# A change to a kernel

A Trainium2 kernel in raw Bass. Each change is traced through the code before it is run; then its result is given, and at the end why.

## The inputs

The reference program's inputs, by name, type and shape:

~~~text
x: float32 [8, 128, 512]
ctx_4096: float32 [8, 128, 512]
L0_attn_Wqkv: float32 [512, 384]
L0_attn_bqkv: float32 [384]
L0_attn_Wo: float32 [128, 512]
L0_attn_bo: float32 [512]
L0_ffn_W: float32 [512, 512]
L0_ffn_b: float32 [512]
L0_ffn_A: float32 [64, 512]
L0_ffn_B: float32 [512, 64]
L0_ffn_gate_w: float32 [4, 512]
L0_ffn_gate_b: float32 [4]
L1_attn_wq: float32 [512, 4096]
L1_attn_wk: float32 [512, 1024]
L1_attn_wv: float32 [512, 1024]
L1_attn_wo: float32 [4096, 512]
L1_xattn_Wq: float32 [512, 4096]
L1_xattn_bq: float32 [4096]
L1_xattn_Wkv: float32 [512, 2048]
L1_xattn_bkv: float32 [2048]
L1_xattn_Wo: float32 [4096, 512]
L1_xattn_bo: float32 [512]
L1_ffn_gate_w: float32 [8, 512]
L1_ffn_lora_A: float32 [8, 64, 512]
L1_ffn_lora_B: float32 [8, 512, 64]
~~~

## The kernel

This version passes the check below. Parts that the changes do not touch are left out, as marked.

~~~python
from contextlib import ExitStack
import concourse.bass as bass
from concourse import mybir
F32 = mybir.dt.float32
F32R = mybir.dt.float32r
U32 = mybir.dt.uint32
ALU = mybir.AluOpType
ACT = mybir.ActivationFunctionType
AX = mybir.AxisListType
P = 128
B = 8
D = 512
NC = D // P
TOK = B * P
HALF = TOK // 2
HB = B // 2
HD = 128
GROUPS = 8
REP = 4
TILES = 2 + REP
WT = TILES * D
WO = NC * D
NT, NO = WT // D, WO // D
RING = 5
K_TILE, V_TILE = 0, NT - 1
L0_K, L0_Q, L0_V, L0_RANKS, L0_OUT, L0_B = range(NT)
SLOT_ATTN, SLOT_XATTN, SLOT_MOE = 1, 1 + GROUPS, 1 + 2 * GROUPS
SLOTS = SLOT_MOE + 1
XH, XD = 8, 16
# ... lines 30 to 38 left out
def build(nc, x_in, ctx_in, w_tile, w_out, biases, consts, rows, out):
    with ExitStack() as stack:
        def sb(name, shape, dt=F32):
            return stack.enter_context(nc.sbuf_tensor(name, shape, dt))
        def sem(name):
            return stack.enter_context(nc.semaphore(name))
        x = sb("x", [P, B, D])
        xTh, xTl = sb("xTh", [P, NC, TOK], F32R), sb("xTl", [P, NC, TOK], F32R)
        cTh, cTl = sb("cTh", [P, NC, TOK], F32R), sb("cTl", [P, NC, TOK], F32R)
# ... lines 48 to 55 left out
        prob = sb("prob", [P, 2, D])
        sm = sb("sm", [P, 2, D])
        m1, m2 = sb("m1", [P, 2, D]), sb("m2", [P, 2, D])
        PTh, PTl = sb("PTh", [P, D], F32R), sb("PTl", [P, D], F32R)
        OTh, OTl = sb("OTh", [P, D], F32R), sb("OTl", [P, D], F32R)
        kvm = sb("kvm", [P, B, P + XH])
# ... lines 62 to 72 left out
        rden = sb("rden", [P, 2, NC, XH])
# ... lines 74 to 79 left out
        ps = stack.enter_context(nc.psum_tensor("ps", [P, 8, D], F32))
        pA = [ps[:, 0, :], ps[:, 1, :]]
        pS = [ps[:, 2, :], ps[:, 3, :]]
        pT = [ps[:, 4, :], ps[:, 5, :]]
        pO, pY = ps[:, 6, :], ps[:, 7, :]
        ident = cst[:, C_ID:C_ID + P]
        cosT = cst[:, C_COS:C_COS + P].unsqueeze(1).to_broadcast([P, HB, P])
        causal = cst[:, C_CAUSAL:C_CAUSAL + P].unsqueeze(1).to_broadcast([P, REP, P])
# ... lines 88 to 97 left out
        c_kv, c_rs, c_kvm = (sem("c_" + n) for n in ("kv", "rs", "kvm"))
# ... lines 99 to 108 left out
        def load_tile_chunk(sp, s, k):
            sp.dma_start(raw[:, (k + NO) % RING, :], w_tile[bass.ds(s, 1), k].rearrange("a p n -> p (a n)"))\
                .then_inc(raw_in[(k + NO) % RING], 16)
        def load_out_chunk(sp, s, k):
            sp.dma_start(raw[:, k, :], w_out[bass.ds(s, 1), k].rearrange("a p n -> p (a n)")).then_inc(raw_in[k], 16)
        def load_out_part(sp, s):
            for k in range(NO):
                sp.wait_ge(t_lo, s * NT + k + 2)
                load_out_chunk(sp, s, k)
        def load_next_tile_part(sp, s):
            for k in range(NT):
                if k == 0:
                    sp.wait_ge(t_lo, s * NT + NT)
                elif k < NT - 1:
                    sp.wait_ge(o_lo, s * NO + k)
# ... lines 124 to 126 left out
        def split_tile_hi(act, s, k, used=None):
            p = (k + NO) % RING
            act.wait_ge(raw_in[p], s * 32 + (32 if k == NT - 1 else 16))
            if used is not None:
                act.wait_ge(*used)
            act.activation(wth[:, k * D:(k + 1) * D], raw[:, p, :], ACT.Copy).then_inc(t_hi, 1)
        def split_tile_lo(pool, s, k):
            c = slice(k * D, (k + 1) * D)
            pool.wait_ge(t_hi, s * NT + k + 1)
            pool.tensor_tensor(wtl[:, c], raw[:, (k + NO) % RING, :], wth[:, c].bitcast(F32), ALU.subtract)\
                .then_inc(t_lo, 1)
        def split_out_hi(act, s, k):
            act.wait_ge(raw_in[k], s * 32 + 32)
            if k == 0 and not (isinstance(s, int) and s == 0):
                act.wait_ge(o_used, s)
            act.activation(woh[:, k * D:(k + 1) * D], raw[:, k, :], ACT.Copy).then_inc(o_hi, 1)
        def split_out_lo(eng, s, k):
            c = slice(k * D, (k + 1) * D)
            eng.wait_ge(o_hi, s * NO + k + 1)
            eng.tensor_tensor(wol[:, c], raw[:, k, :], woh[:, c].bitcast(F32), ALU.subtract).then_inc(o_lo, 1)
        def mm3(pe, o, wh, wl, xh, xl, first, last, before=None):
            mm = pe.matmul(o, wl, xh, start=first, stop=False)
            if before is not None:
                mm.then_inc(before, 1)
# ... lines 151 to 154 left out
        def tile_product(pe, o, t, half, src_h, src_l, before=None):
            cols = slice(half * HALF, (half + 1) * HALF)
            for c in range(NC):
                mm = mm3(pe, o, wt_tile(wth, c, t), wt_tile(wtl, c, t), src_h[:, c, cols], src_l[:, c, cols],
                         c == 0, c == NC - 1, before if c == 0 else None)
            return mm
        def turn_bank(k, b):
            return (pS if k in (attn.k, xattn.k) and b >= HB else pA)[b % 2]
        def turn_pe(pe, k, b):
# ... lines 164 to 169 left out
            for c in range(NC):
                t = pe.transpose(turn_bank(k, b)[:, c * P:(c + 1) * P], x[:, b, c * P:(c + 1) * P], ident)
            t.then_inc(xt_turned, 1)
        def turn_act(act, k, b):
            act.wait_ge(xt_turned, TURNS[k] + b + 1)
            act.activation(xTh[:, :, b * P:(b + 1) * P], four(turn_bank(k, b)), ACT.Copy).then_inc(xt_hi, 1)
# ... lines 176 to 184 left out
        def norm_stats(dve, k, b, summed=None):
# ... lines 186 to 190 left out
            if b % HB == HB - 1:
                h = slice(b - HB + 1, b + 1)
                dve.wait_ge(mv_ready, NORMS[k] + b + 1)
                if k < 2:
                    dve.tensor_scalar(shift[:, h], mv[:, h, 0], -1.0, None, ALU.mult)
                dve.tensor_scalar(vare[:, h], mv[:, h, 1], EPS, None, ALU.add).then_inc(var_ready, 1)
        def norm_pow(pool, k, half):
            h = slice(half * HB, (half + 1) * HB)
            pool.wait_ge(var_ready, HALVES[k] + half + 1)
            pool.tensor_tensor(rstd[:, h], vare[:, h], cst[:, C_POW:C_POW + HB], ALU.pow).then_inc(rstd_ready, 1)
        def norm_shift(pool, k, half):
            h = slice(half * HB, (half + 1) * HB)
            pool.wait_ge(rstd_ready, HALVES[k] + half + 1)
            pool.tensor_tensor(shift[:, h], shift[:, h], rstd[:, h], ALU.mult).then_inc(shift_ready, 1)
        def norm_apply_act(act, k, half):
            act.wait_ge(shift_ready, HALVES[k] + half + 1)
            for b in range(half * HB, (half + 1) * HB):
                act.activation(x[:, b, :], x[:, b, :], ACT.Identity, bias=shift[:, b:b + 1], scale=rstd[:, b:b + 1])\
                    .then_inc(normed, 1)
        def norm_apply(dve, k, half):
            dve.wait_ge(rstd_ready, HALVES[k] + half + 1)
            for b in range(half * HB, (half + 1) * HB):
                dve.tensor_scalar(x[:, b, :], x[:, b, :], mv[:, b, 0:1], rstd[:, b:b + 1], ALU.subtract, ALU.mult)\
                    .then_inc(normed, 1)
        class Softmax:
            def __init__(self, name):
                self.scores = sem(name + "_scores")
                self.masked = sem(name + "_masked") if name == "ga" else None
                self.max = sem(name + "_max")
                self.bias = sem(name + "_bias")
                self.exp = sem(name + "_exp")
                self.recip = sem(name + "_recip")
                self.prob = sem(name + "_prob")
        def soft_max(dve, sf, u, n, mask, s_free=None):
            dve.wait_ge(sf.scores, u + 1)
            src = four(pS[n])
            if mask:
                dve.tensor_tensor(four(sm[:, n, :]), src, causal, ALU.add).then_inc(sf.masked, 1)
                dve.wait_ge(sf.masked, u + 1)
                src = four(sm[:, n, :])
            dve.tensor_reduce(nmax[:, n, :], src, AX.X, ALU.max, negate=True).then_inc(sf.max, 1)
            dve.wait_ge(sf.max, u + 1)
            dve.tensor_scalar(nbias[:, n, :], nmax[:, n, :], SCALE, None, ALU.mult).then_inc(sf.bias, 1)
        def soft_exp(act, sf, u, n, mask):
            act.wait_ge(sf.bias, u + 1)
            for h in range(4):
                src = (sm[:, n, :] if mask else pS[n])[:, h * P:(h + 1) * P]
                a = act.activation(prob[:, n, h * P:(h + 1) * P], src, ACT.Exp, bias=nbias[:, n, h:h + 1],
                                   scale=SCALE, accum_out=esum[:, n, h:h + 1])
            a.then_inc(sf.exp, 1)
        def soft_recip(dve, sf, u, n):
            dve.wait_ge(sf.exp, u + 1)
            dve.reciprocal(rsum[:, n, :], esum[:, n, :]).then_inc(sf.recip, 1)
        def soft_norm(pool, sf, u, n):
            pool.wait_ge(sf.recip, u + 1)
            pool.tensor_tensor(four(prob[:, n, :]), four(prob[:, n, :]),
                               rsum[:, n, :].unsqueeze(2).to_broadcast([P, 4, P]), ALU.mult).then_inc(sf.prob, 1)
        l0 = Softmax("l0")
        a_ready, a_free = sem("l0_tile_ready"), sem("l0_tile_copied")
        l0_vturned, l0_vcopied = sem("l0_vturned"), sem("l0_vcopied")
        l0_pturned, l0_pcopied = sem("l0_pturned"), sem("l0_pcopied")
        l0_o, l0_ohi, l0_olo, l0_y = sem("l0_o"), sem("l0_ohi"), sem("l0_olo"), sem("l0_y")
        L0_TILES = [(t, half) for half in range(2) for t in (L0_K, L0_Q, L0_V)]
        def l0_bank(j):
            return pY if j < 3 else pA[j % 2]
        def l0_dst(t, half):
# ... lines 257 to 263 stand in the diff
        e_gate, e_gcopied, e_gturned = sem("e_gate"), sem("e_gcopied"), sem("e_gturned")
        e_up, e_diff, e_exp, e_hw = (sem("e_" + n) for n in ("up", "diff", "exp", "hw"))
        GATE_BANK = [pT[0], pA[0]]
        e_step = sem("e_step")
        e_scale = sem("e_scale")
        e_turned, e_hi, e_lo, e_y = (sem("e_" + n) for n in ("turned", "hi", "lo", "y"))
        def narrow_product(pe, bank, half, w0, n):
            xc = slice(half * HALF, (half + 1) * HALF)
            for c in range(NC):
                w = slice(w0 + c * P, w0 + c * P + n)
                mm = mm3(pe, bank[0:n, :], wth[:, w], wtl[:, w], xTh[:, c, xc], xTl[:, c, xc], c == 0, c == NC - 1)
            return mm
        def narrow_turn(pe, bank, half, n):
            for j in range(HB):
                t = pe.transpose(bank[:, j * P:j * P + n], prob[0:n, half, j * P:(j + 1) * P], ident[0:n, 0:n])
            return t
        def narrow_copy(act, bank, half, n):
            return act.activation(prob[0:n, half, :], bank[0:n, :], ACT.Copy)
        def cast4(ap, n):
            return ap.unsqueeze(2).to_broadcast([P, HB, n])
        def of_all(c, n):
            return cst[:, c:c + n].unsqueeze(1).to_broadcast([P, HB, n])
        def halves_of(bufs, half, rows=P):
            return bufs[2 * half][0:rows, :], bufs[2 * half + 1][0:rows, :]
        down_bufs = [PTh, PTl, OTh, OTl]
        def e_gates(pe, half):
            pe.wait_ge(xt_lo, TURNS[5] + (half + 1) * HB)
            if half == 0:
                pe.wait_ge(t_lo, SLOTS * NT)
            narrow_product(pe, GATE_BANK[half], half, NC * D, NE).then_inc(e_gate, 1)
        def e_gates_turn(pe, half):
            pe.wait_ge(e_gcopied, half + 1)
            narrow_turn(pe, GATE_BANK[half], half, NE).then_inc(e_gturned, 1)
        def e_gates_copy(act, half):
            act.wait_ge(e_gate, half + 1)
            narrow_copy(act, GATE_BANK[half], half, NE).then_inc(e_gcopied, 1)
        def e_hidden(pe, b):
            pe.wait_ge(xt_lo, TURNS[5] + b + 1)
            if b >= 2:
                pe.wait_ge(e_hw, b - 1)
            xc = slice(b * P, (b + 1) * P)
            for c in range(NC):
                w = slice(c * D, (c + 1) * D)
                mm = mm3(pe, pS[b % 2], xTh[:, c, xc], xTl[:, c, xc], wth[:, w], wtl[:, w], c == 0, c == NC - 1,
                         o_used if b == 1 and c == 0 else None)
            mm.then_inc(e_up, 1)
        def e_exps(act, half):
            act.wait_ge(e_diff, half + 1)
            act.activation(logit[:, :, :], logit[:, :, :], ACT.Exp).then_inc(e_exp, 1)
        def e_choose(dve, half):
            s0 = 14 * half
            lg = logit[:, :, :]
            bank = GATE_BANK[half].rearrange("p (j n) -> p j n", j=HB)[:, :, 0:NE]
            def first_best(n, src, one_hot, top, index):
# ... lines 318 to 321 left out
                dve.scalar_tensor_tensor(below[:, :, :], below[:, :, :], float(NE), of_all(C_IOTA, NE),
                                         ALU.mult, ALU.add).then_inc(e_step, 1)
# ... lines 324 to 334 left out
            dve.scalar_tensor_tensor(second[:, :, :], first[:, :, :], -4.0, lg, ALU.mult, ALU.add)\
# ... lines 336 to 341 left out
            dve.reciprocal(best[:, 5, :], best[:, 5, :]).then_inc(e_scale, 1)
            dve.tensor_tensor(lg, lg, first[:, :, :], ALU.mult).then_inc(e_scale, 1)
            dve.wait_ge(e_scale, 3 * half + 2)
            dve.tensor_tensor(weight[:, half, :, :], lg, cast4(best[:, 5, :], NE), ALU.mult).then_inc(e_scale, 1)
# ... lines 346 to 358 left out
        attn = Grouped("ga", SLOT_ATTN, 3, False)
# ... lines 360 to 395 left out
        def g_pe(pe, g, i, last, nxt):
# ... lines 397 to 417 left out
            def turn_p(b):
                pe.wait_ge(sf.prob, i * B + b + 1)
                turn(use(b), prob[:, b % 2, :])
            def scores(b):
# ... lines 422 to 425 left out
                for h in range(REP):
                    mm = pe.matmul(pS[b % 2][:, h * P:(h + 1) * P], qT[:, h, b * P:(b + 1) * P],
                                   KT[:, b * P:(b + 1) * P], start=True, stop=True)
                    if b == 0 and h == 0:
                        mm.then_inc(o_used, 1)
                mm.then_inc(sf.scores, 1)
# ... lines 432 to 435 left out
            def project(b):
                if b == 0:
                    pe.wait_ge(o_lo, i * NO + (g.slot + 1) * NO)
                pe.wait_ge(g.o_lo, i * B + b + 1)
                pe.wait_ge(g.y_added, i * B + b + 1)
                for h in range(REP):
                    c = slice(h * P, (h + 1) * P)
                    w = slice(h * D, (h + 1) * D)
                    mm = mm3(pe, pY, OTh[:, c], OTl[:, c], woh[:, w], wol[:, w], h == 0, h == REP - 1)
                mm.then_inc(g.y, 1)
# ... lines 446 to 454 left out
            for b in range(1, B):
# ... lines 456 to 465 left out
                elif not last:
# ... lines 467 to 479 left out
            elif g.cross:
# ... lines 481 to 486 left out
        def act_evacuate(act, g, t, half, bank, n, bias=None):
# ... lines 488 to 490 left out
            else:
                act.activation(tile_dst(t, half), bank, ACT.Copy).then_inc(g.vt, 1)
# ... lines 493 to 502 left out
        def g_act(act, g, i, last, nxt):
# ... lines 504 to 511 left out
            def split_high(n, o):
                act.wait_ge(g.turned, i * NU + n + 1)
                act.activation(o, four(pT[n % 2]), ACT.Copy).then_inc(g.t_hi, 1)
            def split_v(half):
                split_high(V1_USE if half else 0, Vh[:, half * HB:(half + 1) * HB, :])
            def exps(b):
# ... lines 518 to 521 left out
                for h in range(REP):
                    c = slice(h * P, (h + 1) * P)
                    src = pS[n][:, c] if g.cross else sm[:, n, c]
                    a = act.activation(prob[:, n, c], src, ACT.Exp, bias=nbias[:, n, h:h + 1],
                                       scale=SCALE, accum_out=esum[:, n, h:h + 1])
                a.then_inc(sf.exp, 1)
            def next_tile(k):
                split_tile_hi(act, i + (g.slot + 1), k, (g.tile_ready, i * TILES_OF + (NT + k + 1)))
            def out_chunks(ks):
                for k in ks:
                    split_out_hi(act, i + g.slot, k)
# ... lines 533 to 542 left out
            for b in range(B):
# ... lines 544 to 561 left out
                act.activation(OTh[:, :], pO, ACT.Copy).then_inc(g.o_hi, 1)
# ... lines 563 to 568 left out
        def dve_rope(dve, g, bank, ready, r, added_before):
# ... lines 570 to 573 left out
            dve.tensor_tensor(four(m1[:, n, :]), four(bank), cosT, ALU.mult)
            for a in range(2):
                s, d = slice((1 - a) * 64, (2 - a) * 64), slice(a * 64, a * 64 + 64)
                sn = cst[s, C_SIN:C_SIN + P].unsqueeze(1).to_broadcast([64, HB, P])
                op = dve.tensor_tensor(four(m2[d, n, :]), four(bank[s, :]), sn, ALU.mult)
# ... lines 579 to 583 left out
        def g_dve(dve, g, i, last, nxt):
# ... lines 585 to 608 left out
            def maxima(b):
# ... lines 610 to 618 left out
                dve.tensor_scalar(nbias[:, n, :], nmax[:, n, :], SCALE, None, ALU.mult).then_inc(sf.bias, 1)
            def recip(b):
                dve.wait_ge(sf.exp, i * B + b + 1)
                dve.reciprocal(rsum[:, b % 2, :], esum[:, b % 2, :]).then_inc(sf.recip, 1)
            def out_chunks(ks):
                for k in ks:
                    split_out_lo(dve, i + g.slot, k)
# ... lines 626 to 665 left out
        def pool_rope(pool, g, t, half, r, value):
            pool.wait_ge(g.rope_m, value)
            pool.tensor_tensor(tile_dst(t, half), m1[:, r % 2, :], m2[:, r % 2, :], ALU.add).then_inc(g.tile_done, 1)
# ... lines 669 to 672 left out
        def g_pool(pool, g, i, last, nxt):
# ... lines 674 to 678 left out
            def norm(b):
                n = b % 2
                pool.wait_ge(sf.recip, i * B + b + 1)
                pool.tensor_tensor(four(prob[:, n, :]), four(prob[:, n, :]),
                                   rsum[:, n, :].unsqueeze(2).to_broadcast([P, 4, P]), ALU.mult).then_inc(sf.prob, 1)
# ... lines 684 to 689 left out
            for b in range(1, B):
# ... lines 691 to 696 left out
                if last and b == HB:
                    norm_pow(pool, g.k, 0)
            if last:
                norm_pow(pool, g.k, 1)
# ... lines 701 to 729 left out
        def _(pe):
            pe.wait_ge(const_in, 16)
            def ctx_turn(b):
# ... lines 733 to 736 left out
                for c in range(NC):
                    cc = slice(c * P, (c + 1) * P)
                    pe.transpose(pT[b % 2][:, cc], prob[:, b % 2, cc], ident)
                    t = pe.transpose(pS[b % 2][:, cc], ctx_raw[:, b, cc], ident)
                t.then_inc(c_turned, 1)
            def ctx_kv(b):
# ... lines 743 to 746 left out
                for c in range(NC):
                    cc = slice(c * P, (c + 1) * P)
                    mm = pe.matmul(pO[:, 0:P], sm[:, b % 2, cc], m1[:, b % 2, cc], start=(c == 0), stop=(c == NC - 1))
                mm.then_inc(c_kv, 1)
# ... lines 751 to 757 left out
            def l0_scores(half):
# ... lines 759 to 761 left out
                for j in range(HB):
                    b = half * HB + j
                    mm = pe.matmul(pS[half][:, j * P:(j + 1) * P], qT[:, 0, b * P:(b + 1) * P],
                                   KT[:, b * P:(b + 1) * P], start=True, stop=True)
                mm.then_inc(l0.scores, 1)
# ... lines 767 to 769 left out
                    t = pe.transpose(pT[half][:, j * P:(j + 1) * P], VT[:, half, j * P:(j + 1) * P], ident)
                t.then_inc(l0_vturned, 1)
            def l0_pturn(half):
                pe.wait_ge(l0.prob, half + 1)
                pe.wait_ge(l0_vcopied, half + 1)
                for j in range(HB):
                    t = pe.transpose(pT[half][:, j * P:(j + 1) * P], prob[:, half, j * P:(j + 1) * P], ident)
                t.then_inc(l0_pturned, 1)
            def l0_values(half):
                pe.wait_ge(l0_pcopied, half + 1)
                if half:
                    pe.wait_ge(l0_olo, half)
                for j in range(HB):
                    c = slice(j * P, (j + 1) * P)
                    mm = pe.matmul(pO[:, c], m1[:, half, c], sm[:, half, c], start=True, stop=True)
                mm.then_inc(l0_o, 1)
            def l0_project(half, j):
                b = half * HB + j
                c, w = slice(j * P, (j + 1) * P), slice(L0_OUT * D, (L0_OUT + 1) * D)
                pe.wait_ge(l0_olo, half + 1)
                if b == 0:
                    pe.wait_ge(t_lo, L0_OUT + 1)
                    pe.wait_ge(a_free, 2 * 3)
                if b >= 2:
                    pe.wait_ge(added, ADDS[0] + b - 1)
                mm3(pe, pA[b % 2], OTh[:, c], OTl[:, c], wth[:, w], wtl[:, w], True, True).then_inc(l0_y, 1)
            for b in range(B):
                turn_pe(pe, 0, b)
                ctx_turn(b)
                if b:
                    ctx_kv(b - 1)
                if b >= 5:
                    l0_tile(b - 5)
            ctx_kv(B - 1)
            l0_tile(3)
            l0_scores(0)
            l0_vturn(0)
            l0_tile(4)
            l0_pturn(0)
            l0_tile(5)
            l0_values(0)
            l0_scores(1)
            l0_vturn(1)
            l0_project(0, 0)
            l0_project(0, 1)
            l0_project(0, 2)
            l0_pturn(1)
            l0_project(0, 3)
            l0_values(1)
            for j in range(HB):
                l0_project(1, j)
# ... lines 821 to 846 stand in the diff
            UP = [pS[0], pS[1], pO, pY]
            pe.wait_ge(t_lo, NT)
            pe.wait_ge(o_lo, NO)
            def f_ranks(half):
                pe.wait_ge(xt_lo, TURNS[2] + (half + 1) * HB)
                narrow_product(pe, pT[half], half, L0_RANKS * D, LR + NE0).then_inc(f_ah, 1)
            def f_ranks_turn(half):
                pe.wait_ge(f_acopied, half + 1)
                narrow_turn(pe, pT[half], half, LR + NE0).then_inc(f_aturned, 1)
            def f_up(b):
                pe.wait_ge(xt_lo, TURNS[2] + b + 1)
                if b >= 4:
                    pe.wait_ge(added, ADDS[2] + b - 3)
                xc = slice(b * P, (b + 1) * P)
                for c in range(NC):
                    w = slice(c * D, (c + 1) * D)
                    mm3(pe, UP[b % 4], xTh[:, c, xc], xTl[:, c, xc], woh[:, w], wol[:, w], c == 0, False)
            def f_turn(half):
                pe.wait_ge(f_hm, half + 1)
                for j in range(HB):
                    t = pe.transpose(pT[half][0:LR, j * P:(j + 1) * P], m1[:, half, j * LR:(j + 1) * LR], ident)
                t.then_inc(f_turned, 1)
            def f_down(b):
                pe.wait_ge(f_lo, b // HB + 1)
                c, w = slice((b % HB) * P, (b % HB + 1) * P), slice(L0_B * D, (L0_B + 1) * D)
                th, tl = halves_of(down_bufs, b // HB, LR)
                mm3(pe, UP[b % 4], th[:, c], tl[:, c], wth[0:LR, w], wtl[0:LR, w], False, True).then_inc(f_y, 1)
            f_ranks(0)
            f_up(0)
            f_ranks_turn(0)
            f_up(1)
            for b in range(HB, B):
                turn_pe(pe, 2, b)
            for b in range(B):
                if b % HB == 0:
                    f_turn(b // HB)
                if b < B - 2:
                    f_up(b + 2)
                if b == 0:
                    f_ranks(1)
                if b == 1:
                    f_ranks_turn(1)
                if b >= B - 2:
                    for c in (0, 1) if b == B - 2 else (2, 3):
                        turn_pe(pe, attn.k, c)
                f_down(b)
            pe_rest(pe, attn, range(NT))
            grouped(pe, g_pe, attn, (xattn.k, xattn))
            grouped(pe, g_pe, xattn, (5, None))
            def e_turn(b):
# ... lines 897 to 899 left out
                for c in range(NC):
                    t = pe.transpose(pT[b % 2][:, c * P:(c + 1) * P], m1[:, b % 2, c * P:(c + 1) * P], ident)
                t.then_inc(e_turned, 1)
            def e_down(b):
# ... lines 904 to 907 left out
                for c in range(NC):
                    cc, w = slice(c * P, (c + 1) * P), slice(c * D, (c + 1) * D)
                    mm = mm3(pe, ps[:, 6 + b % 2, :], th[:, cc], tl[:, cc], woh[:, w], wol[:, w], c == 0, c == NC - 1)
                mm.then_inc(e_y, 1)
# ... lines 912 to 920 left out
            for b in range(B):
# ... lines 922 to 929 left out
                if b == 0:
                    pe.wait_ge(o_lo, SLOTS * NO)
                e_down(b)
        @block.scalar
        def _(act):
            def ctx_exp(b):
                act.wait_ge(c_max, b + 1)
                if b >= 2:
                    act.wait_ge(c_turned, b - 1)
                act.activation(prob[:, b % 2, :], ctx_raw[:, b, :], ACT.Exp, bias=cmax[:, b:b + 1],
                               accum_out=csum[:, b:b + 1]).then_inc(c_exp, 1)
            def l0_evacuate(j):
                t, half = L0_TILES[j]
                act.wait_ge(a_ready, j + 1)
                act.activation(l0_dst(t, half), l0_bank(j), ACT.Identity, bias=tbias[:, t:t + 1]).then_inc(a_free, 1)
            def l0_vcopy(half):
                act.wait_ge(l0_vturned, half + 1)
                act.activation(m1[:, half, :], pT[half], ACT.Copy).then_inc(l0_vcopied, 1)
            def l0_pcopy(half):
                act.wait_ge(l0_pturned, half + 1)
                act.activation(sm[:, half, :], pT[half], ACT.Copy).then_inc(l0_pcopied, 1)
            def l0_out(half):
                act.wait_ge(l0_o, half + 1)
                if half:
                    act.wait_ge(l0_y, HB)
                act.activation(OTh[:, :], pO, ACT.Copy).then_inc(l0_ohi, 1)
            ctx_exp(0)
            for b in range(B):
                turn_act(act, 0, b)
                if b < B - 1:
                    ctx_exp(b + 1)
                act.wait_ge(c_turned, b + 1)
                act.activation(cTh[:, :, b * P:(b + 1) * P], four(pS[b % 2]), ACT.Copy).then_inc(c_act, 1)
                if b >= 2:
                    act.wait_ge(c_kv, b - 1)
                act.activation(sm[:, b % 2, :], pT[b % 2], ACT.Copy).then_inc(c_keys, 1)
                if b < NT - 1:
                    split_tile_hi(act, 0, b)
                if b == 5:
                    act.wait_ge(bias_in, 16)
                if b >= 5:
                    l0_evacuate(b - 5)
            l0_evacuate(3)
            soft_exp(act, l0, 0, 0, False)
            l0_vcopy(0)
            l0_evacuate(4)
            l0_pcopy(0)
            l0_evacuate(5)
            l0_out(0)
            soft_exp(act, l0, 1, 1, False)
            l0_vcopy(1)
            split_tile_hi(act, 0, NT - 1)
            split_out_hi(act, 0, 0)
            l0_pcopy(1)
# ... lines 984 to 1002 stand in the diff
            for b in range(HB):
                turn_act(act, 2, b)
            norm_apply_act(act, 1, 1)
            f_ranks_copy(0)
            for b in range(HB, B):
                turn_act(act, 2, b)
            def f_split(half):
                act.wait_ge(f_turned, half + 1)
                act.activation(halves_of(down_bufs, half, LR)[0], pT[half][0:LR, :], ACT.Copy).then_inc(f_hi, 1)
            f_split(0)
            f_ranks_copy(1)
            for k in range(L0_RANKS, NT - 1):
                split_tile_hi(act, SLOT_ATTN, k, (f_ah, 2))
            f_split(1)
            act.wait_ge(res_ready, BIASES[2] + B)
            act.dma_start(row[:, 0:D], rows[R_BO5:R_BO5 + D].partition_broadcast(P)).then_inc(row_in, 16)
            for b in range(HB):
                turn_act(act, attn.k, b)
            split_tile_hi(act, SLOT_ATTN, NT - 1, (f_y, B))
            act_rest(act, attn, range(NT))
            grouped(act, g_act, attn, (xattn.k, xattn))
            grouped(act, g_act, xattn, (5, None))
            for k in range(NO):
                split_out_hi(act, SLOT_MOE, k)
            turn_act(act, 5, 4)
            turn_act(act, 5, 5)
            for b in range(B):
                if b == 1:
                    turn_act(act, 5, 6)
                    turn_act(act, 5, 7)
                act.wait_ge(e_turned, b + 1)
                act.activation(halves_of(down_bufs, b % 2)[0], pT[b % 2], ACT.Copy).then_inc(e_hi, 1)
                if b == 1:
                    e_gates_copy(act, 1)
                if b == 2:
                    e_exps(act, 1)
        @block.vector
        def _(dve):
            dve.wait_ge(const_in, 16)
            for b in range(B):
                op = dve.tensor_copy(kvm[:, b, P:P + XH], cst[:, C_GROUP:C_GROUP + XH])
            op.then_inc(c_set, 1)
            def ctx_max(b):
                dve.wait_ge(ctx_loaded[b], 16)
                dve.tensor_reduce(cmax[:, b:b + 1], ctx_raw[:, b, :], AX.X, ALU.max, negate=True).then_inc(c_max, 1)
            def ctx_kvm(b):
                dve.wait_ge(c_exp, b + 1)
                dve.reciprocal(crs[:, b:b + 1], csum[:, b:b + 1]).then_inc(c_rs, 1)
                dve.wait_ge(c_rs, b + 1)
                dve.wait_ge(c_kv, b + 1)
                dve.scalar_tensor_tensor(kvm[:, b, 0:P], pO[:, 0:P], crs[:, b:b + 1], cst[:, C_BLOCK:C_BLOCK + P],
                                         ALU.mult, ALU.mult).then_inc(c_kvm, 1)
            def l0_out_low(half):
                dve.wait_ge(l0_ohi, half + 1)
                dve.tensor_tensor(OTl[:, :], pO, OTh[:, :].bitcast(F32), ALU.subtract).then_inc(l0_olo, 1)
            def l0_add(b):
                dve.wait_ge(l0_y, b + 1)
                dve.wait_ge(res_ready, BIASES[0] + b + 1)
                dve.tensor_tensor(x[:, b, :], pA[b % 2], x[:, b, :], ALU.add).then_inc(added, 1)
                norm_stats(dve, 0, b)
            ctx_max(0)
            ctx_max(1)
            for b in range(B):
                if b < B - 2:
                    ctx_max(b + 2)
                turn_dve(dve, 0, b)
                dve.wait_ge(c_act, b + 1)
                dve.tensor_tensor(cTl[:, :, b * P:(b + 1) * P], four(pS[b % 2]),
                                  cTh[:, :, b * P:(b + 1) * P].bitcast(F32), ALU.subtract).then_inc(c_low, 1)
                if b:
                    ctx_kvm(b - 1)
            ctx_kvm(B - 1)
            soft_max(dve, l0, 0, 0, False)
            soft_recip(dve, l0, 0, 0)
            l0_out_low(0)
            soft_max(dve, l0, 1, 1, False)
            l0_add(0)
            soft_recip(dve, l0, 1, 1)
            for b in range(1, HB):
                l0_add(b)
# ... lines 1083 to 1106 stand in the diff
                dve.wait_ge(x2_turned, b + 1)
                dve.tensor_tensor(x[:, b, :], ps[:, 6 + b % 2, :], x[:, b, :], ALU.add).then_inc(added, 1)
                norm_stats(dve, 1, b)
            dve.wait_ge(row_in, 32)
            def f_choose(half):
                s0 = 6 * half
                four_seqs = pT[half].rearrange("p (j n) -> p j n", j=HB)
                lg, bl = logit[:, :, 0:NE0], below[:, :, 0:NE0]
                top, index = best[:, 0, :], best[:, 1, :]
                dve.wait_ge(f_aturned, half + 1)
                dve.tensor_tensor(lg, four_seqs[:, :, LR:LR + NE0],
                                  row[:, D:D + NE0].unsqueeze(1).to_broadcast([P, HB, NE0]), ALU.add)\
                    .then_inc(f_step, 1)
                dve.wait_ge(f_step, s0 + 1)
                dve.tensor_reduce(top, lg, AX.X, ALU.max).then_inc(f_step, 1)
                dve.wait_ge(f_step, s0 + 2)
                dve.tensor_tensor(bl, lg, cast4(top, NE0), ALU.is_lt).then_inc(f_step, 1)
                dve.wait_ge(f_step, s0 + 3)
                dve.scalar_tensor_tensor(bl, bl, float(NE), of_all(C_IOTA, NE0), ALU.mult, ALU.add).then_inc(f_step, 1)
                dve.wait_ge(f_step, s0 + 4)
                dve.tensor_reduce(index, bl, AX.X, ALU.min).then_inc(f_step, 1)
                dve.wait_ge(f_step, s0 + 5)
                dve.tensor_tensor(keep[:, :, :], of_all(C_SEG, LR), cast4(index, LR), ALU.is_le).then_inc(f_step, 1)
                dve.wait_ge(f_step, s0 + 6)
                dve.tensor_tensor(m1[:, half, 0:HB * LR].rearrange("p (j r) -> p j r", j=HB), keep[:, :, :],
                                  four_seqs[:, :, 0:LR], ALU.mult).then_inc(f_hm, 1)
            f_choose(0)
            for b in range(HB, B):
                turn_dve(dve, 2, b)
            for b in range(B):
                if b % HB == 0:
                    dve.wait_ge(f_hi, b // HB + 1)
                    th, tl = halves_of(down_bufs, b // HB, LR)
                    dve.tensor_tensor(tl, pT[b // HB][0:LR, :], th.bitcast(F32), ALU.subtract).then_inc(f_lo, 1)
                if b == 1:
                    f_choose(1)
                if b >= B - 2:
                    for c in (0, 1) if b == B - 2 else (2, 3):
                        turn_dve(dve, attn.k, c)
                dve.wait_ge(f_y, b + 1)
                dve.wait_ge(res_ready, BIASES[2] + b + 1)
                dve.tensor_tensor(x[:, b, :], [pS[0], pS[1], pO, pY][b % 4], x[:, b, :], ALU.add).then_inc(added, 1)
                norm_stats(dve, 2, b)
                if b == 4:
                    norm_apply(dve, 2, 0)
            dve_first(dve, attn, range(2))
            norm_apply(dve, 2, 1)
            for k in range(2, NT):
                dve_first(dve, attn, [k])
                for b in TURNS_AFTER.get(k, ()):
                    turn_dve(dve, attn.k, b)
# ... lines 1158 to 1161 left out
            def e_weigh(b):
# ... lines 1163 to 1165 left out
                if b >= 2:
                    dve.wait_ge(e_turned, b - 1)
                dve.tensor_tensor(m1[:, b % 2, :].rearrange("p (e r) -> p e r", e=NE),
                                  pS[b % 2].rearrange("p (e r) -> p e r", e=NE),
                                  weight[:, b // HB, b % HB, :].unsqueeze(2).to_broadcast([P, NE, D // NE]),
                                  ALU.mult).then_inc(e_hw, 1)
            def e_split(b):
                dve.wait_ge(e_hi, b + 1)
                th, tl = halves_of(down_bufs, b % 2)
                dve.tensor_tensor(tl, pT[b % 2], th.bitcast(F32), ALU.subtract).then_inc(e_lo, 1)
            norm_apply(dve, xattn.k, 1)
            e_weigh(0)
            turn_dve(dve, 5, 4)
            turn_dve(dve, 5, 5)
            e_split(0)
            turn_dve(dve, 5, 6)
            turn_dve(dve, 5, 7)
            e_weigh(1)
            for b in range(B):
                if b < B - 2:
                    e_weigh(b + 2)
                if b < B - 1:
                    e_split(b + 1)
                dve.wait_ge(e_y, b + 1)
                dve.tensor_tensor(x[:, b, :], ps[:, 6 + b % 2, :], x[:, b, :], ALU.add).then_inc(added, 1)
                norm_stats(dve, 5, b)
                if b == 1:
                    e_choose(dve, 1)
                if b == B - 2:
                    norm_apply(dve, 5, 0)
            norm_apply(dve, 5, 1)
        @block.gpsimd
        def _(pool):
            pool.wait_ge(const_in, 16)
            for b in range(B):
                bc = slice(b * P, (b + 1) * P)
                pool.wait_ge(c_low, b + 1)
                if b >= 2:
                    pool.wait_ge(c_kv, b - 1)
                pool.tensor_tensor(four(m1[:, b % 2, :]), cTh[:, :, bc].bitcast(F32), cTl[:, :, bc].bitcast(F32), ALU.add)\
                    .then_inc(c_copied, 1)
                if b < NT - 1:
                    split_tile_lo(pool, 0, b)
            for b in range(HB):
                residual_bias(pool, 0, b, 2)
            soft_norm(pool, l0, 0, 0)
            for b in range(HB, B):
                residual_bias(pool, 0, b, 2)
            soft_norm(pool, l0, 1, 1)
            split_tile_lo(pool, 0, NT - 1)
# ... lines 1216 to 1229 stand in the diff
                residual_bias(pool, 2, b, 3)
            for k in range(L0_RANKS, NT - 1):
                split_tile_lo(pool, SLOT_ATTN, k)
            norm_pow(pool, 2, 0)
            norm_pow(pool, 2, 1)
            split_tile_lo(pool, SLOT_ATTN, NT - 1)
            pool_first(pool, attn, range(NT))
            grouped(pool, g_pool, attn, (xattn.k, xattn))
            for b in range(B):
                residual_bias(pool, xattn.k, b, 4)
            grouped(pool, g_pool, xattn, (5, None))
            for k in range(NO):
                split_out_lo(pool, SLOT_MOE, k)
            norm_pow(pool, 5, 0)
            norm_pow(pool, 5, 1)
def constants():
    import numpy as np
    c = np.zeros((P, CONSTS), np.float32)
    c[:, C_ID:C_ID + P] = np.eye(P)
    inv = 1.0 / 500000.0 ** (np.arange(0, HD, 2, dtype=np.float64) / HD)
    wavelen = 2.0 * np.pi / inv
    smooth = (1024 / wavelen - 1.0) / (4.0 - 1.0)
    scaled = np.where(wavelen > 1024 / 1.0, inv / 8.0, inv)
    mid = (wavelen <= 1024 / 1.0) & (wavelen >= 1024 / 4.0)
    scaled = np.where(mid, (1 - smooth) * inv / 8.0 + smooth * inv, scaled).astype(np.float32)
    emb = np.arange(P, dtype=np.float32)[:, None] * scaled[None, :]
    cos, sin = np.cos(emb).T, np.sin(emb).T
    c[:, C_COS:C_COS + P] = np.concatenate([cos, cos])
    c[:, C_SIN:C_SIN + P] = np.concatenate([sin, -sin])
    c[:, C_CAUSAL:C_CAUSAL + P] = np.where(np.tril(np.ones((P, P))) > 0, 0.0, NEG)
    head = np.arange(P) // XD
    c[:, C_BLOCK:C_BLOCK + P] = head[:, None] == head[None, :]
    c[:, C_GROUP:C_GROUP + XH] = head[:, None] == np.arange(XH)[None, :]
    c[:, C_SEG:C_SEG + LR] = np.searchsorted([8, 16, 32, 64], np.arange(LR), side="right")
    c[:, C_IOTA:C_IOTA + NE] = np.arange(NE)
    c[:, C_POW:C_POW + 8] = -0.5
    return c
def chunks(w):
    return w.reshape(-1, P, w.shape[1]).transpose(1, 0, 2)
def layout(a):
    import numpy as np
    wt = np.zeros((SLOTS, NT, P, D), np.float32)
    wo = np.zeros((SLOTS, NO, P, D), np.float32)
    bias = np.zeros((P, SLOTS, 8), np.float32)
    def tile(s, t, w):
        wt[s, t] = chunks(w).reshape(P, D)
    def columns(w, n):
        return w[:, n * P:(n + 1) * P]
    for t, n in ((L0_K, 1), (L0_V, 2), (L0_Q, 0)):
        tile(0, t, columns(a["L0_attn_Wqkv"], n))
        bias[:, 0, t] = a["L0_attn_bqkv"][n * P:(n + 1) * P]
    wt[0, L0_OUT] = a["L0_attn_Wo"]
    ranks = wt[0, L0_RANKS].reshape(P, NC, P)
# ... lines 1283 to 1285 left out
    wo[0] = a["L0_ffn_W"].T.reshape(NO, P, D)
    for g in range(GROUPS):
        s = SLOT_ATTN + g
# ... lines 1289 to 1292 left out
        wo[s] = a["L1_attn_wo"][g * D:(g + 1) * D].reshape(NO, P, D)
# ... lines 1294 to 1301 left out
        wo[s] = a["L1_xattn_Wo"][g * D:(g + 1) * D].reshape(NO, P, D)
    s = SLOT_MOE
    wt[s, :NC] = a["L1_ffn_lora_A"].reshape(D, D).T.reshape(NC, P, D)
    wt[s, NC].reshape(P, NC, P)[:, :, :NE] = chunks(a["L1_ffn_gate_w"].T)
    wo[s] = a["L1_ffn_lora_B"].transpose(0, 2, 1).reshape(NO, P, D)
# ... lines 1307 to 1324 left out
~~~

## The check

Each version is built for the chip and then run in the instruction-level simulator with its race detector on. The run must end, and the outputs must be finite and agree with the reference within bounds. A version can fail by a data race, a semaphore race, a deadlock, NaN or inf, wrong values, a read of memory that it has not written, or a refusal by the build. The simulator fills memory that was never written with NaN and refuses most reads of bytes that still belong to an earlier tile.

## Change 1, to the kernel above

~~~diff
--- before.py
+++ after.py
@@ -257,7 +257,12 @@
             c = slice(half * HALF, (half + 1) * HALF)
             return {L0_K: KT[:, c], L0_V: VT[:, half, :], L0_Q: qT[:, 0, c]}[t]
         x2_exp, x2_num, x2_rden = sem("x2_exp"), sem("x2_num"), sem("x2_rden")
-        x2_mul, x2_turned = sem("x2_mul"), sem("x2_turned")
+        x2_copied, x2_mul, x2_turned = sem("x2_copied"), sem("x2_mul"), sem("x2_turned")
+        def x2_banks(b):
+            pair = 2 + 2 * (b % 2)
+            return ps[:, pair:pair + 2, 0:2 * (P + XH)].rearrange("p k (c w) -> p k c w", c=2)
+        def by_chunk(buf, b):
+            return buf[:, b % 2].rearrange("p (k c) w -> p k c w", k=2)
         f_ah, f_acopied, f_aturned, f_hm = (sem("f_" + n) for n in ("ah", "acopied", "aturned", "hm"))
         f_step = sem("f_step")
         f_turned, f_hi, f_lo, f_y = (sem("f_" + n) for n in ("turned", "hi", "lo", "y"))
@@ -821,26 +826,27 @@
             def x2_product(b):
                 pe.wait_ge(x2_exp, b + 1)
                 if b >= 2:
-                    pe.wait_ge(x2_mul, 2 * (b - 1))
-                pair = 2 + 2 * (b % 2)
+                    pe.wait_ge(x2_copied, b - 1)
+                    pe.wait_ge(x2_rden, b - 1)
                 for c in range(NC):
-                    o = ps[:, pair + c // 2, (c % 2) * (P + XH):(c % 2 + 1) * (P + XH)]
-                    mm = pe.matmul(o, prob[:, b % 2, c * P:(c + 1) * P], kvm[:, b, :], start=True, stop=True)
+                    mm = pe.matmul(x2_banks(b)[:, c // 2, c % 2, :], prob[:, b % 2, c * P:(c + 1) * P], kvm[:, b, :], start=True, stop=True)
                 mm.then_inc(x2_num, 1)
             def x2_turn(b):
-                pe.wait_ge(x2_mul, 2 * (b + 1))
+                pe.wait_ge(x2_mul, b + 1)
                 if b >= 2:
                     pe.wait_ge(added, ADDS[1] + b - 1)
                 for c in range(NC):
                     t = pe.transpose(ps[:, 6 + b % 2, c * P:(c + 1) * P], m2[:, b % 2, c * P:(c + 1) * P], ident)
                 t.then_inc(x2_turned, 1)
-            for b in range(B):
-                x2_product(b)
-                if b == B - 1:
+            x2_product(0)
+            x2_product(1)
+            for b in range(B - 1):
+                if b < B - 2:
+                    x2_product(b + 2)
+                if b == B - 2:
                     turn_pe(pe, 2, 0)
                     turn_pe(pe, 2, 1)
-                if b:
-                    x2_turn(b - 1)
+                x2_turn(b)
             turn_pe(pe, 2, 2)
             turn_pe(pe, 2, 3)
             x2_turn(B - 1)
@@ -984,19 +990,30 @@
             l0_out(1)
             act.wait_ge(res_ready, BIASES[0] + B)
             act.dma_start(row[:, 0:D], rows[R_B1:R_B1 + D].partition_broadcast(P)).then_inc(row_in, 16)
-            norm_apply_act(act, 0, 0)
-            for b in range(B):
-                if b == HB:
-                    norm_apply_act(act, 0, 1)
+            def x2_exps(b):
                 act.wait_ge(normed, NORMS[0] + b + 1)
                 if b >= 2:
                     act.wait_ge(x2_num, b - 1)
                 act.activation(prob[:, b % 2, :], x[:, b, :], ACT.Exp).then_inc(x2_exp, 1)
-                if 1 <= b < NO:
-                    split_out_hi(act, 0, b)
-                elif HB <= b < HB + L0_RANKS:
-                    split_tile_hi(act, SLOT_ATTN, b - HB, (l0_y, B))
-            norm_apply_act(act, 1, 0)
+            norm_apply_act(act, 0, 0)
+            x2_exps(0)
+            x2_exps(1)
+            for b in range(B):
+                if b == 2:
+                    norm_apply_act(act, 0, 1)
+                if b < B - 2:
+                    x2_exps(b + 2)
+                act.wait_ge(x2_num, b + 1)
+                if b >= 2:
+                    act.wait_ge(x2_mul, b - 1)
+                act.activation(m1[:, b % 2, :].rearrange("p (k c w) -> p k c w", k=2, c=2), x2_banks(b)[:, :, :, 0:P],
+                               ACT.Copy).then_inc(x2_copied, 1)
+                if b < NO - 1:
+                    split_out_hi(act, 0, b + 1)
+                elif b < NO - 1 + L0_RANKS:
+                    split_tile_hi(act, SLOT_ATTN, b - (NO - 1), (l0_y, B))
+                if b == 6:
+                    norm_apply_act(act, 1, 0)
             def f_ranks_copy(half):
                 act.wait_ge(f_ah, half + 1)
                 narrow_copy(act, pT[half], half, LR + NE0).then_inc(f_acopied, 1)
@@ -1083,24 +1100,16 @@
             l0_out_low(1)
             for b in range(HB, B):
                 l0_add(b)
-            def x2_divide(b):
-                pair = 2 + 2 * (b % 2)
-                dve.wait_ge(x2_num, b + 1)
-                both = ps[:, pair:pair + 2, 0:2 * (P + XH)].rearrange("p k (c w) -> p k c w", c=2)
-                dve.reciprocal(rden[:, b % 2, :, :].rearrange("p (k c) g -> p k c g", k=2), both[:, :, :, P:P + XH])\
-                    .then_inc(x2_rden, 1)
-                dve.wait_ge(x2_rden, b + 1)
-                if b >= 2:
-                    dve.wait_ge(x2_turned, b - 1)
-                for k in range(2):
-                    o = m2[:, b % 2, 2 * k * P:2 * (k + 1) * P].rearrange("p (c g e) -> p c g e", c=2, g=XH)
-                    i0 = both[:, k, :, 0:P].rearrange("p c (g e) -> p c g e", g=XH)
-                    r = rden[:, b % 2, 2 * k:2 * k + 2, :].unsqueeze(3).to_broadcast([P, 2, XH, XD])
-                    dve.tensor_tensor(o, i0, r, ALU.mult).then_inc(x2_mul, 1)
-            x2_divide(0)
-            for b in range(B):
-                if b < B - 1:
-                    x2_divide(b + 1)
+            def x2_recip(b):
+                dve.wait_ge(x2_copied, b + 1)
+                if b >= 2:
+                    dve.wait_ge(x2_mul, b - 1)
+                dve.reciprocal(by_chunk(rden, b), x2_banks(b)[:, :, :, P:P + XH]).then_inc(x2_rden, 1)
+            x2_recip(0)
+            x2_recip(1)
+            for b in range(B):
+                if b < B - 2:
+                    x2_recip(b + 2)
                 if b >= B - 2:
                     for c in (0, 1) if b == B - 2 else (2, 3):
                         turn_dve(dve, 2, c)
@@ -1216,14 +1225,26 @@
             split_out_lo(pool, 0, 0)
             norm_pow(pool, 0, 0)
             norm_shift(pool, 0, 0)
-            for k in range(1, NO):
-                split_out_lo(pool, 0, k)
+            def x2_weigh(b):
+                pool.wait_ge(x2_copied, b + 1)
+                pool.wait_ge(x2_rden, b + 1)
+                if b >= 2:
+                    pool.wait_ge(x2_turned, b - 1)
+                pool.tensor_tensor(m2[:, b % 2, :].rearrange("p (g e) -> p g e", e=XD),
+                                   m1[:, b % 2, :].rearrange("p (g e) -> p g e", e=XD),
+                                   rden[:, b % 2].rearrange("p c g -> p (c g)").unsqueeze(2).to_broadcast([P, NC * XH, XD]),
+                                   ALU.mult).then_inc(x2_mul, 1)
             norm_pow(pool, 0, 1)
             norm_shift(pool, 0, 1)
+            for b in range(B):
+                x2_weigh(b)
+                if b < NO - 1:
+                    split_out_lo(pool, 0, b + 1)
+                if b == HB:
+                    norm_pow(pool, 1, 0)
+                    norm_shift(pool, 1, 0)
             for k in range(L0_RANKS):
                 split_tile_lo(pool, SLOT_ATTN, k)
-            norm_pow(pool, 1, 0)
-            norm_shift(pool, 1, 0)
             norm_pow(pool, 1, 1)
             norm_shift(pool, 1, 1)
             for b in range(B):
~~~

### Trace

1. The diff, hunk by hunk.
- Names: adds the semaphore `x2_copied`, plus the views `x2_banks(b)` (banks 2,3 or 4,5, 272 columns each) and `by_chunk`.
- PE: `x2_product` now waits on `x2_copied` and `x2_rden`; `x2_turn` waits for `x2_mul` at `b + 1`; products run two ahead of turns.
- ACT: `x2_exps` runs two ahead, a new PSUM to `m1` copy appears, and the norm applies and weight splits move.
- DVE: `x2_divide` becomes `x2_recip`, writing `rden` only.
- Pool: new `x2_weigh` (`m1` times `rden` into `m2`); `split_out_lo` 1 to 3 and the norm-1 half-0 pow and shift move into its loop.

2. Shapes and legality. `ps[:, pair:pair+2, 0:272]` with `c=2` gives [128,2,2,136], and `[:, c // 2, c % 2, :]` is 136 columns at offset 0 or 136 of bank pair+c//2, the old address. One matmul stays in one bank.
The ACT input `[:, :, :, 0:P]` is [128,2,2,128] and its output view of `m1` has the same shape; element (k,c,w) lands at (2k+c)*128+w. `rden[:, b % 2]` is [4,8], flattened to 32 and broadcast over 16. Group g of the 32-by-16 view of `m1` is chunk g//8, head g%8, matching `rden`.
Pool touches only `m1`, `rden` and `m2`, all SBUF, so the Trainium skill's rule that GpSimd cannot reach PSUM is met. ACT and DVE read PSUM as fp32.

3. First trips of the pipeline. ACT: `norm_apply_act(act, 0, 0)`, exps 0 and 1. PE: product 0 at `x2_exp` 1, product 1 at 2. ACT b=0: exps(2) needs `x2_num` 1, then copy 0 gives `x2_copied` 1. DVE `x2_recip(0)` waits for 1 and gives `x2_rden` 1. PE b=0: product 2 needs `x2_exp` 3, `x2_copied` 1, `x2_rden` 1; all are produced without product 2. Pool `x2_weigh(0)` gives `x2_mul` 1, and `x2_turn(0)` follows.
ACT b=1: exps(3) needs `x2_num` 2, copy 1. DVE recip(1) runs before its loop. The start moves.

4. Does Pool's `norm_pow(pool, 0, 1)` before weigh(0) block? It waits for the second half's variance, produced by `l0_add(7)` on DVE ahead of recip(0). That add needs `l0_project(1, 3)`, before `x2_product(0)` on PE, and residual biases issued earlier on Pool. No link returns to x2. ACT needs the result at b=2 in `norm_apply_act(act, 0, 1)`, before exps(4), the first to need `normed` for b=4.

5. Middle trip, b=3. ACT: exps(5) needs `x2_num` 4, from product 3 (PE b=1, needing `x2_copied` 2 and `x2_rden` 2). Copy 3 needs `x2_mul` 2, from weigh(1).
DVE b=3: recip(5) needs `x2_copied` 6, which is ACT b=5. That needs `x2_num` 6 (product 5, at PE b=3 before turn 3, requiring copied and rden 4) and `x2_mul` 4. Weigh(3) needs `x2_rden` 4 (DVE b=1) and `x2_turned` 2. Turn(2) on PE needs `added` for b=0, from DVE b=0. No cycle.

6. Does the norm at Pool `b == HB` wedge? After weigh(4), `norm_pow(pool, 1, 0)` waits for stats of b=3. DVE reaches them after recip(5) and `x2_turned` 4; turn(3) needs `x2_mul` 4 and `added` for b=1. Recip(5) needs mul 4 only, and ACT copy 5 needs mul 4 only. Pool has issued five multiplies by then, so the wait is satisfied.
ACT b=6 first needs `x2_num` 7 and `x2_mul` 5, then waits for this shift after copying 6. Product 6 (PE b=4) precedes turn(4) and needs `x2_copied` and `x2_rden` 5, both available.

7. Last trips. PE b=6: `turn_pe(pe, 2, 0)` and 1 use `pA`, since `attn.k` is the third argument 3 in its constructor and so differs from 2. They concern x normalised by ACT b=6, which step 6 shows is reached; the helper's own waits are left out. Turn(6) needs weigh(6), which needs recip(6) at DVE b=4 and `x2_turned` 5.
ACT b=7 needs `x2_num` 8 (product 7, PE b=5) and `x2_mul` 6, then leaves its loop for `turn_act(act, 2, 0)`. DVE b=6 can therefore do the low halves, which lets PE pass turns 2 and 3 and reach `x2_turn(7)`. DVE's wait for `x2_turned` 8 comes after its own turns 2 and 3. It closes.

8. Weight splits. ACT b=0,1,2 split out chunks 1,2,3; b=3,4,5 split tiles 0,1,2, as `L0_RANKS` is 3. Pool issues `split_out_lo` 1,2,3 after weigh 0,1,2. `split_out_lo(1)` needs `o_hi` 2, at the end of ACT b=0.
Tile 0's load waits for `t_lo` 6, all first-slot splits; tiles 1 and 2 wait for `o_lo` 1 and 2. Pool reaches `o_lo` 2 after weigh(0), which ACT b=3 does not gate. The Pool tile-low splits follow the whole loop and need `t_hi` from ACT b=3 to 5. Is the final norm half held behind them? They are ready before ACT asks for that half, so no.

9. Data hazards in SBUF.
- `m1`: ACT copy b overwrites slot b%2 after `x2_mul` reaches b-1, weigh(b-2) complete. Earlier, PE read `m1` in `l0_values`; copy 0 follows `x2_num` 1 and ACT waited for `l0_o` 2 in `l0_out(1)`. Later, `f_choose` writes it from DVE after `x2_turned` 8, which implies all eight multiplies.
- `rden`: recip(b) has the same `x2_mul` b-1 guard; weigh(b) waits for `x2_rden` b+1.
- `m2`: weigh(b) waits for `x2_turned` b-1; turn(b) waits for `x2_mul` b+1.
- `prob`: exps(b) waits for `x2_num` b-1.
Every added read has its full slot written first: 512 columns of `m1` and 32 of `rden`.

10. PSUM banks. Copy and reciprocal now both read the same pair from two engines; the Trainium skill counts read against read in one bank and quadrant as a collision. `dve.wait_ge(x2_copied, b + 1)` puts recip strictly after the copy. Could product b+2 overwrite before recip has read? `pe.wait_ge(x2_rden, b - 1)` covers it, alongside the copied wait.
After the loop, `f_ranks(0)` takes bank 4 and `f_up(0)` bank 2; PE has by then passed `x2_mul` 8, implying both reads of every pair. Banks 6 and 7 keep the `added` guard; for b=0,1 `x2_mul` descends from a DVE reciprocal after `l0_out_low(1)`.

11. Norm state. `shift` and `vare` half 0 are rewritten by stats(1,3). ACT's applies of norm 0 precede its exps, and the chain exp, num, copied, mul, turned, add reaches DVE. `rstd` half 0, rewritten by `norm_pow(pool, 1, 0)`, follows `var_ready` at the end of that chain. Half 1 is read at ACT b=2, and its rewrite waits for adds up to b=7.
`normed` has ACT as its only source here, in order 0/0, 0/1, 1/0, 1/1. `x2_mul`, `x2_copied` and `x2_rden` each have one incrementing engine and monotone waits, so no wait can be met by a foreign increment.

12. Weighing. No cycle, unguarded reuse or shape mismatch appears. The riskiest new access is the DVE reciprocal on the banks ACT copies; `dve.wait_ge(x2_copied, b + 1)` and PE's `x2_rden` wait close it on both sides. What remains uncertain is in the left-out helper lines, such as those of `turn_pe` and `norm_stats`. The forecast is a pass.

Verdict before the run: it passes the check (chance of passing: 88 in 100).

### Result

The version passed the check.

## Why change 1 passed

A near version failed with a data race:

~~~text
PsumBankConflict: PSUM bank conflict (core 0): DVE READ(ps) and the earlier Activation READ(ps) both use PSUM bank 2, partitions 0-31, and nothing orders them: the earlier instruction is Activation instruction #68 and engine DVE is only synchronized with Activation instructions through #65.
Prior Instruction I-3212 : ACT Activation wait:S[x2_num]>=1 out=[dt.float32@m1_set:[[1024, 128], [1, 512]]] in=[dt.float32@ps_set+1024:[[4096, 128], [512, 2], [136, 2], [1, 128]], 0, 1, 0] func=ActivationFunctionType.Copy  update:S[x2_copied]++1
[cut]
~~~

From that version to this one:

~~~diff
--- before.py
+++ after.py
@@ -1102,5 +1102,5 @@
                 l0_add(b)
             def x2_recip(b):
-                dve.wait_ge(x2_num, b + 1)
+                dve.wait_ge(x2_copied, b + 1)
                 if b >= 2:
                     dve.wait_ge(x2_mul, b - 1)
~~~

The easiest place to break is the pair of PSUM banks that now has two readers. In the passing kernel only DVE read it: `x2_divide` took both the denominators and the numerators. The change lets ACT copy `x2_banks(b)[:, :, :, 0:P]` into `m1` while DVE takes the reciprocal of columns `P:P + XH` of the same banks.

The columns are disjoint, but that does not help. The PSUM skill page counts read against read by two engines in one bank and quadrant as a collision, and the message enforces that.

`dve.wait_ge(x2_copied, b + 1)` keeps it right: the increment sits on the copy itself. The near version waited on `x2_num`, which only says the matmuls are done. Both engines could then start on that signal. Its message names Activation #68, I-3212, a copy from `ps_set+1024` into `m1` that waits for `x2_num` at 1, so copy 0 on bank 2. DVE was synchronized with Activation only through #65. The DVE instruction is cut from the message; likely it is the reciprocal of `x2_recip(0)`.

On the other side, product b+2 waits for both `x2_copied` and `x2_rden` at b + 1, so neither read is overwritten.

On a chip. No chip run of this version is shown, and a pass in the simulator leaves that open.

The trace in hindsight. Step 10 decided it: it named the copy and the reciprocal as two reads of one bank pair and closed them with the `x2_copied` wait, the exact line by which the failing near version differs. The counts in steps 3 to 8 recount correctly, among them product 5 needing `x2_copied` and `x2_rden` at 4. Step 7 rested on left-out lines for the third `Grouped` argument being `k` and for the waits inside `turn_pe`; step 11 leans on the partly printed `norm_stats`. The pass settles those doubts for the checker.

To carry over. When a change gives a second engine a read of a PSUM bank, check that the two reads are ordered with each other, even on disjoint columns; a shared wait on the producing matmul does not order them.
